# Gated attention over weighted mean and variance, then a quantised feed-forward layer

A Trainium2 kernel in raw Bass, and a series of changes to it. Each change is traced through the code, then its result is given.

The kernel handles two batches per tile on 128 partitions and keeps all tiles of `X`, `CTX`, `MEAN` and `VAR` in SBUF. For each tile the tensor engine projects queries, keys and values, forms eight score chunks over four PSUM banks, turns the normalised probabilities and weighs values and their squares into sums. The scalar engine takes exponentials and copies results out of PSUM, the vector engine does maxima, statistics and low-part splits, GpSimd does powers, products and subtractions, and the sync engine moves data. A second phase scales the context by the root of the variance, normalises again and multiplies by dequantised weights, two tiles at a time through buffers indexed by `i`. Every engine runs its own instruction stream, and counting semaphores with per-tile or per-chunk thresholds order them.

## The inputs

The reference program's inputs, by name, type and shape:

~~~text
x: float32 [16, 64, 512]
ctx_4096: float32 [16, 64, 512]
g_xattn: float32 [1]
g_ffn: float32 [1]
L0_xattn_Wq: float32 [64, 64]
L0_xattn_bq: float32 [64]
L0_xattn_Wk: float32 [64, 64]
L0_xattn_bk: float32 [64]
L0_xattn_Ws: float32 [64, 64]
L0_xattn_bs_: float32 [64]
L0_ffn_weight_q: int32 [512, 512]
L0_ffn_scales_and_zeros: float32 [4, 512, 2]
~~~

## The kernel

This version passes the check below.

~~~python
from contextlib import ExitStack
import concourse.bass as bass
from concourse import mybir
F32 = mybir.dt.float32
F32R = mybir.dt.float32r
I32 = mybir.dt.int32
ALU = mybir.AluOpType
ACT = mybir.ActivationFunctionType
AX_X = mybir.AxisListType.X
EPS = 1e-5
QUANT_ZERO = 8.0
P = 128
def gated_attention_ffn(nc, x, context, params, weight_q_t, scales_zeros, out):
    BATCHES, C, N = x.shape
    TILES = BATCHES // 2
    JC = N // P
    CHUNKS = 2 * JC
    GROUPS = weight_q_t.shape[0] // P
    AHEAD_S, AHEAD_E = 3, 2
    SBANKS = 4
    LAST = CHUNKS * TILES
    DMA = 16
    STACK = 6 * DMA
    assert 2 * C == P and N == 512 and CHUNKS % SBANKS == 0
    x_tiles = x.rearrange("(t b) c n -> t (b c) n", b=2)
    context_tiles = context.rearrange("(t b) c n -> t (b c) n", b=2)
    out_tiles = out.rearrange("(t b) c n -> t (b c) n", b=2)
    with ExitStack() as ctx:
        def sb(name, shape, dt=F32):
            return ctx.enter_context(nc.sbuf_tensor(name, shape, dt))
        def bank(name):
            return ctx.enter_context(nc.psum_tensor(name, [P, 512], F32))
        def sem(name):
            return ctx.enter_context(nc.semaphore(name))
        X = sb("X", [P, TILES, N])
        CTX = sb("CTX", [P, TILES, N])
        MEAN = sb("MEAN", [P, TILES, N])
        VAR = sb("VAR", [P, TILES, N])
        params_sb = sb("params_sb", [P, params.shape[1]])
        w_qk = params_sb[:, 0:2 * P].rearrange("p (w o) -> p w o", w=2)
        w_s = params_sb[:, 2 * P:3 * P]
        b_qk = params_sb[:, 3 * P:3 * P + 2]
        gates = params_sb[:, 3 * P + 2:3 * P + 4]
        b_s = params_sb[:, 3 * P + 4:3 * P + 4 + C]
        w_qk_hi = sb("w_qk_hi", [P, 2, P], F32R)
        w_qk_lo = sb("w_qk_lo", [P, 2, P], F32R)
        xn = sb("xn", [P, N])
        x_hi = sb("x_hi", [P, N], F32R)
        x_lo = sb("x_lo", [P, N], F32R)
        c_hi = sb("c_hi", [P, N], F32R)
        c_lo = sb("c_lo", [P, N], F32R)
        ctx_now = sb("ctx_now", [P, N])
        stats = sb("stats", [P, 2, 6])
        mean_var = sb("mean_var", [P, 2, 2])
        var_eps = sb("var_eps", [P, 2])
        rstd = sb("rstd", [P, 2])
        q_hi = sb("q_hi", [P, N], F32R)
        q_lo = sb("q_lo", [P, N], F32R)
        k_hi = sb("k_hi", [P, N], F32R)
        k_lo = sb("k_lo", [P, N], F32R)
        q_stack = [sb(f"q_stack{b}", [P, N], F32R) for b in range(2)]
        k_same = [sb(f"k_same{b}", [P, N], F32R) for b in range(2)]
        k_cross = [sb(f"k_cross{b}", [P, N], F32R) for b in range(2)]
        probs = [sb(f"probs{i}", [P, N]) for i in range(SBANKS)]
        neg_max = sb("neg_max", [P, CHUNKS])
        den = sb("den", [P, CHUNKS])
        rden = sb("rden", [P, CHUNKS])
        probs_t = [sb(f"probs_t{b}", [P, JC, N]) for b in range(2)]
        values = sb("values", [P, JC, 2, 2, C])
        mean_sq = sb("mean_sq", [P, N])
        ident = sb("ident", [P, P])
        power = sb("power", [P, 2])
        tanh_g = sb("tanh_g", [P, 2])
        w_int = sb("w_int", [P, GROUPS, N], I32)
        sz = sb("sz", [P, GROUPS, 2, N])
        w_deq = [sb(f"w_deq{i}", [P, N]) for i in range(2)]
        w_hi = sb("w_hi", [P, GROUPS, N], F32R)
        w_lo = sb("w_lo", [P, GROUPS, N], F32R)
        scaled = [sb(f"scaled{i}", [P, N]) for i in range(2)]
        stats2 = [sb(f"stats2{i}", [P, 6]) for i in range(2)]
        mean_var2 = [sb(f"mean_var2{i}", [P, 2]) for i in range(2)]
        var_eps2 = [sb(f"var_eps2{i}", [P, 1]) for i in range(2)]
        rstd2 = [sb(f"rstd2{i}", [P, 1]) for i in range(2)]
        neg_mean2 = [sb(f"neg_mean2{i}", [P, 1]) for i in range(2)]
        shift2 = [sb(f"shift2{i}", [P, 1]) for i in range(2)]
        y = [sb(f"y{i}", [P, N]) for i in range(2)]
        yt_hi = [sb(f"yt_hi{i}", [P, N], F32R) for i in range(2)]
        yt_lo = [sb(f"yt_lo{i}", [P, N], F32R) for i in range(2)]
        result = [sb(f"result{i}", [P, N]) for i in range(2)]
        score_bank = [bank(f"score_bank{i}") for i in range(SBANKS)]
        turn_bank = [bank(f"turn_bank{i}") for i in range(2)]
        pv_bank = bank("pv_bank")
        proj_bank = bank("proj_bank")
        params_loaded = sem("params_loaded")
        first_loaded = [[sem(f"first_{a}_loaded{i}") for a in ("x", "ctx")] for i in range(3)]
        tile_loaded = sem("tile_loaded")
        ffn_w_loaded = sem("ffn_w_loaded")
        ctx_now_loaded = sem("ctx_now_loaded")
        stacked = [sem(f"stacked{b}") for b in range(2)]
        stored = [sem(f"stored{i}") for i in range(2)]
        consts_ready = sem("consts_ready")
        ident_zeroed = sem("ident_zeroed")
        ident_ready = sem("ident_ready")
        w_hi_ready = sem("w_hi_ready")
        w_split = sem("w_split")
        gates_ready = sem("gates_ready")
        stats_done = sem("stats_done")
        mean_var_done = sem("mean_var_done")
        var_eps_done = sem("var_eps_done")
        rstd_done = sem("rstd_done")
        xn_done = sem("xn_done")
        ctxn_done = sem("ctxn_done")
        x_hi_done = sem("x_hi_done")
        c_hi_done = sem("c_hi_done")
        x_lo_done = sem("x_lo_done")
        c_lo_done = sem("c_lo_done")
        q_done = sem("q_done")
        k_done = sem("k_done")
        q_hi_done = sem("q_hi_done")
        k_hi_done = sem("k_hi_done")
        q_lo_done = sem("q_lo_done")
        k_lo_done = sem("k_lo_done")
        s_done = sem("s_done")
        s_kept = sem("s_kept")
        s_squared = sem("s_squared")
        scores_done = sem("scores_done")
        max_done = sem("max_done")
        exp_done = sem("exp_done")
        rden_done = sem("rden_done")
        probs_done = sem("probs_done")
        turned = sem("turned")
        turned_kept = sem("turned_kept")
        pv_done = sem("pv_done")
        sums_kept = sem("sums_kept")
        mean_squared = sem("mean_squared")
        var_done = sem("var_done")
        xm_done = sem("xm_done")
        relu_done = sem("relu_done")
        w_scaled = sem("w_scaled")
        w_deq_done = sem("w_deq_done")
        ffn_hi_done = sem("ffn_hi_done")
        ffn_lo_done = sem("ffn_lo_done")
        root_done = sem("root_done")
        scaled_done = sem("scaled_done")
        x2_done = sem("x2_done")
        stats2_done = sem("stats2_done")
        mean_var2_done = sem("mean_var2_done")
        var_eps2_done = sem("var_eps2_done")
        rstd2_done = sem("rstd2_done")
        shift2_done = sem("shift2_done")
        y_done = sem("y_done")
        y_turned = sem("y_turned")
        yt_hi_done = sem("yt_hi_done")
        yt_lo_done = sem("yt_lo_done")
        ffn_done = sem("ffn_done")
        result_done = sem("result_done")
        def tile_of(tensor, t):
            if isinstance(t, int):
                return tensor[:, t, :]
            return tensor[:, bass.ds(t, 1), :].rearrange("p a n -> p (a n)")
        def half_of(tensor, t, b):
            if isinstance(t, int):
                return tensor[C * b:C * b + C, t, :]
            return tensor[C * b:C * b + C, bass.ds(t, 1), :].rearrange("p a n -> p (a n)")
        def dram_tile(ap, t):
            if isinstance(t, int):
                return ap[t]
            return ap[bass.ds(t, 1)].rearrange("a p n -> p (a n)")
        def held(eng, count):
            return count if isinstance(count, int) else eng.to_reg(count)
        def bank_of(t, which):
            return pv_bank if which == 1 and is_first(t) else proj_bank
        def sums_bank(t, b):
            return proj_bank if isinstance(t, int) and (t, b) == (TILES - 1, 1) else pv_bank
        def over_tiles(eng, body):
            body(0)
            with eng.Fori(1, TILES - 2) as t:
                body(t)
            body(TILES - 2)
            body(TILES - 1)
        def is_first(t):
            return isinstance(t, int) and t == 0
        def has_next(t):
            return not isinstance(t, int) or t + 1 < TILES
        def has_second_next(t):
            return not isinstance(t, int) or t + 2 < TILES
        block = ctx.enter_context(nc.Block())
        @block.sync
        def _(sp):
            def load(t, x_loaded, ctx_loaded):
                sp.dma_start(tile_of(X, t), dram_tile(x_tiles, t)).then_inc(x_loaded, DMA)
                sp.dma_start(tile_of(CTX, t), dram_tile(context_tiles, t)).then_inc(ctx_loaded, DMA)
            def stack(b, *copies):
                for dst, half, src in copies:
                    sp.dma_start(dst[b][C * half:C * half + C, :].bitcast(F32),
                                 src[C * b:C * b + C, :].bitcast(F32)).then_inc(stacked[b], DMA)
            q_hi_copies, q_lo_copies = [(q_stack, 0, q_hi)], [(q_stack, 1, q_lo)]
            k_hi_copies, k_lo_copies = [(k_same, 0, k_hi), (k_cross, 1, k_hi)], [(k_same, 1, k_lo), (k_cross, 0, k_lo)]
            all_copies = q_hi_copies + q_lo_copies + k_hi_copies + k_lo_copies
            load(0, *first_loaded[0])
            sp.dma_start(params_sb[:, :], params).then_inc(params_loaded, DMA)
            load(1, *first_loaded[1])
            sp.wait_ge(q_hi_done, 1)
            stack(0, *q_hi_copies)
            sp.wait_ge(q_lo_done, 1)
            stack(0, *q_lo_copies)
            sp.wait_ge(k_hi_done, 1)
            stack(0, *k_hi_copies)
            sp.wait_ge(k_lo_done, 1)
            stack(0, *k_lo_copies)
            stack(1, *all_copies)
            load(2, *first_loaded[2])
            sp.dma_start(ctx_now[:, :], dram_tile(context_tiles, 0)).then_inc(ctx_now_loaded, DMA)
            def body(t):
                if not has_next(t):
                    return
                sp.wait_ge(q_lo_done, t + 2)
                sp.wait_ge(scores_done, CHUNKS * t + JC)
                stack(0, *q_hi_copies, *q_lo_copies)
                sp.wait_ge(k_hi_done, t + 2)
                stack(0, *k_hi_copies)
                sp.wait_ge(k_lo_done, t + 2)
                stack(0, *k_lo_copies)
                sp.wait_ge(s_done, t + 1)
                sp.dma_start(ctx_now[:, :], dram_tile(context_tiles, t + 1)).then_inc(ctx_now_loaded, DMA)
                sp.wait_ge(scores_done, CHUNKS * t + CHUNKS)
                stack(1, *all_copies)
            body(0)
            load(3, tile_loaded, tile_loaded)
            sp.dma_start(w_int[:, :, :], weight_q_t.rearrange("(g p) o -> p g o", p=P)).then_inc(ffn_w_loaded, DMA)
            for g in range(GROUPS):
                sp.dma_start(sz[:, g, :, :], scales_zeros[g].partition_broadcast(P)).then_inc(ffn_w_loaded, DMA)
            with sp.Fori(1, TILES - 4) as t:
                body(t)
                sp.wait_ge(tile_loaded, 2 * DMA * t)
                load(t + 3, tile_loaded, tile_loaded)
            for t in range(TILES - 4, TILES):
                body(t)
                if t + 3 < TILES:
                    sp.wait_ge(tile_loaded, 2 * DMA * t)
                    load(t + 3, tile_loaded, tile_loaded)
            sp.wait_ge(result_done, 1)
            sp.dma_start(dram_tile(out_tiles, 0), result[0][:, :]).then_inc(stored[0], DMA)
            sp.wait_ge(result_done, 2)
            sp.dma_start(dram_tile(out_tiles, 1), result[1][:, :]).then_inc(stored[1], DMA)
            with sp.Fori(2, TILES - 1, 2) as u:
                for i in range(2):
                    sp.wait_ge(result_done, u + i + 1)
                    sp.dma_start(dram_tile(out_tiles, u + i), result[i][:, :]).then_inc(stored[i], DMA)
            for i in range(2):
                sp.wait_ge(stored[i], DMA * TILES // 2)
        @block.tensor
        def _(pe):
            def project(t, which):
                hi, lo, hi_done, lo_done, done = (
                    (x_hi, x_lo, x_hi_done, x_lo_done, q_done), (c_hi, c_lo, c_hi_done, c_lo_done, k_done))[which]
                into = bank_of(t, which)
                pe.wait_ge(hi_done, t + 1)
                pe.wait_ge(lo_done, t + 1)
                pe.matmul(into[:, :], w_qk_hi[:, which, :], hi[:, :], start=True, stop=False)
                pe.matmul(into[:, :], w_qk_hi[:, which, :], lo[:, :], start=False, stop=False)
                pe.matmul(into[:, :], w_qk_lo[:, which, :], hi[:, :], start=False, stop=True).then_inc(done, 1)
            def scores(t, c):
                b, j = c // JC, c % JC
                if j == 0:
                    pe.wait_ge(stacked[b], STACK * (t + 1))
                if not (is_first(t) and c < SBANKS):
                    pe.wait_ge(exp_done, CHUNKS * t + c - SBANKS + 1)
                q_part = q_stack[b][:, P * j:P * j + P]
                pe.matmul(score_bank[c % SBANKS][:, :], q_part, k_same[b][:, :], start=True, stop=False)
                pe.matmul(score_bank[c % SBANKS][:, :], q_part, k_cross[b][:, :],
                          start=False, stop=True).then_inc(scores_done, 1)
            def turn(t, c):
                pe.wait_ge(probs_done, CHUNKS * t + c + 1)
                if not (is_first(t) and c < 2):
                    pe.wait_ge(turned_kept, CHUNKS * t + c - 1)
                for i in range(JC):
                    last = pe.transpose(turn_bank[c % 2][:, P * i:P * i + P],
                                        probs[c % SBANKS][:, P * i:P * i + P], ident[:, :])
                last.then_inc(turned, 1)
            def weigh(t, b, i):
                if i == 0:
                    pe.wait_ge(turned_kept, CHUNKS * t + JC * b + JC)
                    pe.wait_ge(s_squared, 2 * t + b + 1)
                    if sums_bank(t, b) is proj_bank:
                        pe.wait_ge(s_kept, 2 * t + 2)
                    elif not (is_first(t) and b == 0):
                        pe.wait_ge(sums_kept, 2 * (2 * t + b))
                mm = pe.matmul(sums_bank(t, b)[:, :], values[:, i, b, :, :].rearrange("p a c -> p (a c)"),
                               probs_t[b][:, i, :], start=(i == 0), stop=(i == JC - 1))
                if i == JC - 1:
                    mm.then_inc(pv_done, 1)
            def value_product(t):
                pe.wait_ge(ctx_now_loaded, DMA * (t + 1))
                k_tile = t + 1 if has_next(t) else t
                pe.wait_ge(k_hi_done, k_tile + 1)
                pe.wait_ge(k_lo_done, k_tile + 1)
                for i in range(JC):
                    last = pe.matmul(proj_bank[:, P * i:P * i + P], ctx_now[:, P * i:P * i + P], w_s,
                                     start=True, stop=True)
                last.then_inc(s_done, 1)
            pe.wait_ge(w_split, 1)
            project(0, 0)
            project(0, 1)
            for c in range(AHEAD_S):
                scores(0, c)
            pe.wait_ge(q_lo_done, 1)
            project(1, 0)
            pe.wait_ge(ident_ready, 1)
            def body(t):
                for c in range(CHUNKS):
                    if c + AHEAD_S < CHUNKS:
                        scores(t, c + AHEAD_S)
                    elif has_next(t):
                        scores(t + 1, c + AHEAD_S - CHUNKS)
                    if c == 7 and has_second_next(t):
                        pe.wait_ge(s_kept, 2 * t + 2)
                        project(t + 2, 0)
                    if c == 3 and not is_first(t):
                        weigh(t - 1, 1, 3)
                    if c == 7:
                        weigh(t, 0, 3)
                    turn(t, c)
                    if c == 0 and has_next(t):
                        pe.wait_ge(q_hi_done, t + 2)
                        pe.wait_ge(q_lo_done, t + 2)
                        project(t + 1, 1)
                    if c in (1, 2) and not is_first(t):
                        for i in ((0, 1), (2,))[c - 1]:
                            weigh(t - 1, 1, i)
                    if c in (5, 6):
                        for i in ((0, 1), (2,))[c - 5]:
                            weigh(t, 0, i)
                    if c == 2:
                        value_product(t)
            over_tiles(pe, body)
            for i in range(JC):
                weigh(TILES - 1, 1, i)
            def turn_y(u, i):
                pe.wait_ge(y_done, u + 1)
                if not (isinstance(u, int) and u < 2):
                    pe.wait_ge(yt_lo_done, u - 1)
                for g in range(GROUPS):
                    last = pe.transpose(score_bank[i][:, P * g:P * g + P], y[i][:, P * g:P * g + P], ident[:, :])
                last.then_inc(y_turned, 1)
            def feed_forward(u, i):
                pe.wait_ge(yt_hi_done, u + 1)
                pe.wait_ge(yt_lo_done, u + 1)
                if not (isinstance(u, int) and u < 2):
                    pe.wait_ge(result_done, u - 1)
                for g in range(GROUPS):
                    hi, lo = (a[i][:, P * g:P * g + P] for a in (yt_hi, yt_lo))
                    pe.matmul(score_bank[2 + i][:, :], hi, w_hi[:, g, :], start=(g == 0), stop=False)
                    pe.matmul(score_bank[2 + i][:, :], hi, w_lo[:, g, :], start=False, stop=False)
                    mm = pe.matmul(score_bank[2 + i][:, :], lo, w_hi[:, g, :], start=False,
                                   stop=(g == GROUPS - 1))
                mm.then_inc(ffn_done, 1)
            pe.wait_ge(exp_done, LAST)
            turn_y(0, 0)
            turn_y(1, 1)
            pe.wait_ge(ffn_hi_done, GROUPS)
            pe.wait_ge(ffn_lo_done, GROUPS)
            feed_forward(0, 0)
            def pair(u):
                turn_y(u, 0)
                feed_forward(u - 1, 1)
                turn_y(u + 1, 1)
                feed_forward(u, 0)
            pair(2)
            with pe.Fori(4, TILES - 1, 2) as u:
                pair(u)
            feed_forward(TILES - 1, 1)
        @block.scalar
        def _(act):
            def keep_hi(t, which):
                if which == 0:
                    act.wait_ge(q_done, t + 1)
                    if not is_first(t):
                        act.wait_ge(stacked[0], STACK * t)
                        act.wait_ge(stacked[1], STACK * t)
                    act.activation(q_hi[:, :], proj_bank[:, :], ACT.Identity,
                                   bias=b_qk[:, 0:1]).then_inc(q_hi_done, 1)
                else:
                    act.wait_ge(k_done, t + 1)
                    act.activation(k_hi[:, :], bank_of(t, 1)[:, :], ACT.Identity,
                                   bias=b_qk[:, 1:2]).then_inc(k_hi_done, 1)
            def exponentials(t, c):
                act.wait_ge(max_done, CHUNKS * t + c + 1)
                if not (is_first(t) and c < SBANKS):
                    act.wait_ge(turned, CHUNKS * t + c - SBANKS + 1)
                act.activation(probs[c % SBANKS][:, :], score_bank[c % SBANKS][:, :], ACT.Exp,
                               bias=neg_max[:, c:c + 1], accum_out=den[:, c:c + 1]).then_inc(exp_done, 1)
            def keep_turned(t, c):
                b, j = c // JC, c % JC
                act.wait_ge(turned, CHUNKS * t + c + 1)
                if j == 0 and not is_first(t):
                    act.wait_ge(pv_done, 2 * t + b - 1)
                act.copy(probs_t[b][:, :, P * j:P * j + P],
                         turn_bank[c % 2][:, :].rearrange("p (i n) -> p i n", i=JC)).then_inc(turned_kept, 1)
            def keep_sums(t, b):
                count = held(act, 2 * t + b + 1)
                act.wait_ge(params_loaded, DMA)
                act.wait_ge(pv_done, count)
                act.copy(half_of(MEAN, t, b), sums_bank(t, b)[0:C, :]).then_inc(sums_kept, 1)
                act.copy(half_of(VAR, t, b), sums_bank(t, b)[C:P, :]).then_inc(sums_kept, 1)
            def root(u):
                act.wait_ge(relu_done, u + 1)
                act.activation(tile_of(VAR, u), tile_of(VAR, u), ACT.Sqrt).then_inc(root_done, 1)
            act.wait_ge(params_loaded, DMA)
            act.activation(tanh_g[:, :], gates, ACT.Tanh).then_inc(gates_ready, 1)
            keep_hi(0, 0)
            keep_hi(0, 1)
            for c in range(AHEAD_E):
                exponentials(0, c)
            keep_hi(1, 0)
            def body(t):
                for c in range(CHUNKS):
                    if c == 1 and has_next(t):
                        keep_hi(t + 1, 1)
                    if c + AHEAD_E < CHUNKS:
                        exponentials(t, c + AHEAD_E)
                    elif has_next(t):
                        exponentials(t + 1, c + AHEAD_E - CHUNKS)
                    if c == 0 and not is_first(t):
                        keep_sums(t - 1, 0)
                    if c > 0:
                        keep_turned(t, c - 1)
                    elif not is_first(t):
                        keep_turned(t - 1, CHUNKS - 1)
                    if c == 4 and not is_first(t):
                        keep_sums(t - 1, 1)
                    if c == 7 and has_second_next(t):
                        keep_hi(t + 2, 0)
                    if c >= 6 and not has_next(t):
                        root(c - 6)
            over_tiles(act, body)
            keep_turned(TILES - 1, CHUNKS - 1)
            keep_sums(TILES - 1, 0)
            def keep_y_hi(u, i):
                act.wait_ge(y_turned, u + 1)
                if not (isinstance(u, int) and u < 2):
                    act.wait_ge(ffn_done, u - 1)
                act.copy(yt_hi[i][:, :], score_bank[i][:, :]).then_inc(yt_hi_done, 1)
            def normalise_y(u, i):
                count = held(act, u + 1)
                act.wait_ge(params_loaded, DMA)
                act.wait_ge(shift2_done, count)
                if not (isinstance(u, int) and u < 2):
                    act.wait_ge(y_turned, u - 1)
                act.activation(y[i][:, :], tile_of(X, u), ACT.Identity, bias=shift2[i][:, 0:1],
                               scale=rstd2[i][:, 0:1]).then_inc(y_done, 1)
            def pair(u):
                for i in range(2):
                    keep_y_hi(u - 2 + i, i)
                    normalise_y(u + i, i)
            for u in range(2, 4):
                root(u)
            normalise_y(0, 0)
            keep_sums(TILES - 1, 1)
            normalise_y(1, 1)
            with act.Fori(4, TILES - 2) as u:
                root(u)
            pair(2)
            root(TILES - 2)
            root(TILES - 1)
            with act.Fori(4, TILES - 1, 2) as u:
                pair(u)
            keep_y_hi(TILES - 2, 0)
            keep_y_hi(TILES - 1, 1)
        @block.vector
        def _(dve):
            def statistics(t):
                if isinstance(t, int) and t < 3:
                    dve.wait_ge(first_loaded[t][0], DMA)
                    dve.bn_stats(stats[:, 0, :], tile_of(X, t))
                    dve.wait_ge(first_loaded[t][1], DMA)
                else:
                    count = held(dve, 2 * DMA * (t - 2))
                    dve.wait_ge(params_loaded, DMA)
                    dve.wait_ge(tile_loaded, count)
                    dve.bn_stats(stats[:, 0, :], tile_of(X, t))
                dve.bn_stats(stats[:, 1, :], tile_of(CTX, t)).then_inc(stats_done, 1)
                count = held(dve, t + 1)
                dve.wait_ge(params_loaded, DMA)
                dve.wait_ge(stats_done, count)
                dve.bn_aggr(mean_var[:, 0, :], stats[:, 0, :])
                dve.bn_aggr(mean_var[:, 1, :], stats[:, 1, :]).then_inc(mean_var_done, 1)
                dve.wait_ge(mean_var_done, t + 1)
                dve.tensor_scalar(var_eps[:, 0:1], mean_var[:, 0, 1:2], 1.0 + EPS, EPS * EPS, ALU.mult, ALU.add)
                dve.tensor_scalar(var_eps[:, 1:2], mean_var[:, 1, 1:2], EPS, None,
                                  ALU.add).then_inc(var_eps_done, 1)
            def normalise(t, which):
                dve.wait_ge(rstd_done, t + 1)
                if which == 0:
                    if not is_first(t):
                        dve.wait_ge(x_lo_done, t)
                        dve.wait_ge(q_done, t)
                    dve.tensor_scalar(xn[:, :], tile_of(X, t), mean_var[:, 0, 0:1], rstd[:, 0:1],
                                      ALU.subtract, ALU.mult).then_inc(xn_done, 1)
                    dve.wait_ge(xn_done, t + 1)
                    dve.tensor_copy(x_hi[:, :], xn[:, :]).then_inc(x_hi_done, 1)
                else:
                    if not is_first(t):
                        dve.wait_ge(k_done, t)
                    dve.tensor_scalar(tile_of(CTX, t), tile_of(CTX, t), mean_var[:, 1, 0:1], rstd[:, 1:2],
                                      ALU.subtract, ALU.mult).then_inc(ctxn_done, 1)
                    count = held(dve, t + 1)
                    dve.wait_ge(params_loaded, DMA)
                    dve.wait_ge(ctxn_done, count)
                    dve.tensor_copy(c_hi[:, :], tile_of(CTX, t)).then_inc(c_hi_done, 1)
            def keep_lo(t, which):
                hi, lo, hi_done, lo_done = ((q_hi, q_lo, q_hi_done, q_lo_done),
                                            (k_hi, k_lo, k_hi_done, k_lo_done))[which]
                dve.wait_ge(hi_done, t + 1)
                dve.scalar_tensor_tensor(lo[:, :], bank_of(t, which)[:, :], b_qk[:, which:which + 1],
                                         hi[:, :].bitcast(F32), ALU.add, ALU.subtract).then_inc(lo_done, 1)
            def maximum(t, c):
                dve.wait_ge(scores_done, CHUNKS * t + c + 1)
                dve.tensor_reduce(neg_max[:, c:c + 1], score_bank[c % SBANKS][:, :], AX_X, ALU.max,
                                  negate=True).then_inc(max_done, 1)
            def reciprocal(t, c):
                dve.wait_ge(exp_done, CHUNKS * t + c + 1)
                dve.reciprocal(rden[:, c:c + 1], den[:, c:c + 1]).then_inc(rden_done, 1)
            def with_mean(t):
                dve.wait_ge(sums_kept, 4 * (t + 1))
                dve.scalar_tensor_tensor(tile_of(X, t), tile_of(MEAN, t), tanh_g[:, 0:1], tile_of(X, t),
                                         ALU.mult, ALU.add).then_inc(xm_done, 1)
            def square_mean(t):
                if not is_first(t):
                    dve.wait_ge(var_done, t)
                dve.tensor_tensor(mean_sq[:, :], tile_of(MEAN, t), tile_of(MEAN, t),
                                  ALU.mult).then_inc(mean_squared, 1)
            def variance(t):
                dve.wait_ge(mean_squared, t + 1)
                dve.tensor_tensor(tile_of(VAR, t), tile_of(VAR, t), mean_sq[:, :],
                                  ALU.subtract).then_inc(var_done, 1)
            def relu(t):
                dve.wait_ge(var_done, t + 1)
                dve.tensor_scalar(tile_of(VAR, t), tile_of(VAR, t), 0.0, None, ALU.max).then_inc(relu_done, 1)
            def keep_values(t, b):
                dve.wait_ge(s_done, t + 1)
                if b == 1 and not is_first(t):
                    dve.wait_ge(pv_done, 2 * t)
                dve.tensor_tensor(values[:, :, b, 0, :],
                                  proj_bank[:, :].rearrange("p (i b c) -> p i b c", b=2, c=C)[:, :, b, :],
                                  b_s.unsqueeze(1).broadcast_to([P, JC, C]),
                                  ALU.add).then_inc(s_kept, 1)
            def after_attention(u, i):
                dve.wait_ge(scaled_done, u + 1)
                dve.scalar_tensor_tensor(tile_of(X, u), scaled[i][:, :], tanh_g[:, 0:1], tile_of(X, u),
                                         ALU.mult, ALU.add).then_inc(x2_done, 1)
                count = held(dve, u + 1)
                dve.wait_ge(params_loaded, DMA)
                dve.wait_ge(x2_done, count)
                dve.bn_stats(stats2[i][:, :], tile_of(X, u)).then_inc(stats2_done, 1)
                count = held(dve, u + 1)
                dve.wait_ge(params_loaded, DMA)
                dve.wait_ge(stats2_done, count)
                dve.bn_aggr(mean_var2[i][:, :], stats2[i][:, :]).then_inc(mean_var2_done, 1)
                dve.wait_ge(mean_var2_done, u + 1)
                if not (isinstance(u, int) and u < 2):
                    dve.wait_ge(shift2_done, u - 1)
                dve.tensor_scalar(neg_mean2[i][:, :], mean_var2[i][:, 0:1], -1.0, None, ALU.mult)
                dve.tensor_scalar(var_eps2[i][:, :], mean_var2[i][:, 1:2], EPS, None,
                                  ALU.add).then_inc(var_eps2_done, 1)
            def scale_weights(g):
                if g >= 2:
                    dve.wait_ge(ffn_lo_done, g - 1)
                else:
                    dve.wait_ge(ffn_w_loaded, (1 + GROUPS) * DMA)
                dve.scalar_tensor_tensor(w_deq[g % 2][:, :], w_int[:, g, :], -QUANT_ZERO, sz[:, g, 0, :],
                                         ALU.add, ALU.mult).then_inc(w_scaled, 1)
            def weights_hi(g):
                dve.wait_ge(w_deq_done, g + 1)
                dve.tensor_copy(w_hi[:, g, :], w_deq[g % 2][:, :]).then_inc(ffn_hi_done, 1)
            statistics(0)
            dve.wait_ge(params_loaded, DMA)
            dve.tensor_copy(w_qk_hi[:, :, :], w_qk).then_inc(w_hi_ready, 1)
            dve.wait_ge(w_hi_ready, 1)
            dve.tensor_tensor(w_qk_lo[:, :, :], w_qk, w_qk_hi[:, :, :].bitcast(F32),
                              ALU.subtract).then_inc(w_split, 1)
            normalise(0, 0)
            normalise(0, 1)
            keep_lo(0, 0)
            keep_lo(0, 1)
            statistics(1)
            normalise(1, 0)
            normalise(1, 1)
            dve.wait_ge(gates_ready, 1)
            for c in range(AHEAD_S):
                maximum(0, c)
                if c > 0:
                    reciprocal(0, c - 1)
            keep_lo(1, 0)
            def body(t):
                for c in range(CHUNKS):
                    if c + AHEAD_S < CHUNKS:
                        maximum(t, c + AHEAD_S)
                    elif has_next(t):
                        maximum(t + 1, c + AHEAD_S - CHUNKS)
                    if c + AHEAD_E < CHUNKS:
                        reciprocal(t, c + AHEAD_E)
                    elif has_next(t):
                        reciprocal(t + 1, c + AHEAD_E - CHUNKS)
                    if c == 1 and has_next(t):
                        keep_lo(t + 1, 1)
                    if not is_first(t):
                        if c == 5:
                            with_mean(t - 1)
                            square_mean(t - 1)
                        if c == 6:
                            variance(t - 1)
                        if c == 7:
                            relu(t - 1)
                    if c == 3:
                        keep_values(t, 0)
                    if c == 4:
                        keep_values(t, 1)
                    if has_second_next(t):
                        if c == 2:
                            statistics(t + 2)
                        if c == 4:
                            normalise(t + 2, 0)
                        if c == 6:
                            normalise(t + 2, 1)
                        if c == 7:
                            keep_lo(t + 2, 0)
                    else:
                        g = (t - TILES + 2) * (GROUPS // 2)
                        late = 3 * (t - TILES + 2)
                        if c == 0:
                            scale_weights(g)
                        if c == 1:
                            weights_hi(g)
                        if c == 5 - late:
                            scale_weights(g + 1)
                        if c == 6 - late:
                            weights_hi(g + 1)
            over_tiles(dve, body)
            after_attention(0, 0)
            after_attention(1, 1)
            def keep_y_lo(u, i):
                dve.wait_ge(yt_hi_done, u + 1)
                dve.tensor_tensor(yt_lo[i][:, :], score_bank[i][:, :], yt_hi[i][:, :].bitcast(F32),
                                  ALU.subtract).then_inc(yt_lo_done, 1)
            def add_ffn(u, i):
                dve.wait_ge(ffn_done, u + 1)
                if not (isinstance(u, int) and u < 2):
                    dve.wait_ge(stored[i], DMA // 2 * (u - i))
                dve.scalar_tensor_tensor(result[i][:, :], score_bank[2 + i][:, :], tanh_g[:, 1:2],
                                         tile_of(X, u), ALU.mult, ALU.add).then_inc(result_done, 1)
            def step(u, i):
                keep_y_lo(u, i)
                if u == 0:
                    with_mean(TILES - 1)
                    square_mean(TILES - 1)
                if u + 2 < TILES:
                    after_attention(u + 2, i)
                if u == 1:
                    variance(TILES - 1)
                    relu(TILES - 1)
                if u > 0:
                    add_ffn(u - 1, 1 - i)
            for u in range(TILES):
                step(u, u % 2)
            add_ffn(TILES - 1, 1)
        @block.gpsimd
        def _(pool):
            def inverse_deviation(t):
                pool.wait_ge(var_eps_done, t + 1)
                pool.tensor_tensor(rstd[:, :], var_eps[:, :], power[:, :], ALU.pow).then_inc(rstd_done, 1)
            def split_lo(t, which):
                whole, hi, lo, hi_done, lo_done, used = (
                    (xn[:, :], x_hi, x_lo, x_hi_done, x_lo_done, q_done),
                    (tile_of(CTX, t), c_hi, c_lo, c_hi_done, c_lo_done, k_done))[which]
                pool.wait_ge(hi_done, t + 1)
                if not is_first(t):
                    pool.wait_ge(used, t)
                pool.tensor_tensor(lo[:, :], whole, hi[:, :].bitcast(F32), ALU.subtract).then_inc(lo_done, 1)
            def normalise_probs(t, c):
                count = held(pool, CHUNKS * t + c + 1)
                pool.wait_ge(ident_ready, 1)
                pool.wait_ge(rden_done, count)
                pool.tensor_scalar(probs[c % SBANKS][:, :], probs[c % SBANKS][:, :], rden[:, c:c + 1], 1.0,
                                   ALU.mult, ALU.mult).then_inc(probs_done, 1)
            def square_values(t, b):
                pool.wait_ge(s_kept, 2 * t + b + 1)
                pool.tensor_tensor(values[:, :, b, 1, :], values[:, :, b, 0, :], values[:, :, b, 0, :],
                                   ALU.mult).then_inc(s_squared, 1)
            def dequantise(g):
                pool.wait_ge(w_scaled, g + 1)
                pool.tensor_tensor(w_deq[g % 2][:, :], w_deq[g % 2][:, :], sz[:, g, 1, :],
                                   ALU.add).then_inc(w_deq_done, 1)
            def weights_lo(g):
                pool.wait_ge(ffn_hi_done, g + 1)
                pool.tensor_tensor(w_lo[:, g, :], w_deq[g % 2][:, :], w_hi[:, g, :].bitcast(F32),
                                   ALU.subtract).then_inc(ffn_lo_done, 1)
            pool.memset(ident[:, :], 0.0).then_inc(ident_zeroed, 1)
            pool.memset(power[:, :], -0.5).then_inc(consts_ready, 1)
            pool.wait_ge(ident_zeroed, 1)
            pool.affine_select(out=ident[:, :], in_=ident[:, :], compare_op=ALU.not_equal, fill=1.0, base=0,
                               pattern=[[-1, P]], channel_multiplier=1).then_inc(ident_ready, 1)
            pool.wait_ge(consts_ready, 1)
            inverse_deviation(0)
            split_lo(0, 0)
            split_lo(0, 1)
            inverse_deviation(1)
            split_lo(1, 0)
            split_lo(1, 1)
            for c in range(AHEAD_E):
                normalise_probs(0, c)
            def body(t):
                for c in range(CHUNKS):
                    if c + AHEAD_E < CHUNKS:
                        normalise_probs(t, c + AHEAD_E)
                    elif has_next(t):
                        normalise_probs(t + 1, c + AHEAD_E - CHUNKS)
                    if c == 3:
                        square_values(t, 0)
                    if c == 4:
                        square_values(t, 1)
                    if has_second_next(t):
                        if c == 2:
                            inverse_deviation(t + 2)
                        if c == 5:
                            split_lo(t + 2, 0)
                        if c == 6:
                            split_lo(t + 2, 1)
                    else:
                        g = (t - TILES + 2) * (GROUPS // 2)
                        late = 3 * (t - TILES + 2)
                        if c == 0:
                            dequantise(g)
                        if c == 1:
                            weights_lo(g)
                        if c == 5 - late:
                            dequantise(g + 1)
                        if c == 6 - late:
                            weights_lo(g + 1)
            over_tiles(pool, body)
            def scale_context(u, i):
                pool.wait_ge(root_done, u + 1)
                if not (isinstance(u, int) and u < 2):
                    pool.wait_ge(x2_done, u - 1)
                pool.tensor_tensor(scaled[i][:, :], tile_of(CTX, u), tile_of(VAR, u),
                                   ALU.mult).then_inc(scaled_done, 1)
            def inverse_deviation2(u, i):
                pool.wait_ge(var_eps2_done, u + 1)
                if not (isinstance(u, int) and u < 2):
                    pool.wait_ge(y_done, u - 1)
                pool.tensor_tensor(rstd2[i][:, :], var_eps2[i][:, :], power[:, 0:1],
                                   ALU.pow).then_inc(rstd2_done, 1)
                pool.wait_ge(rstd2_done, u + 1)
                pool.tensor_tensor(shift2[i][:, :], neg_mean2[i][:, :], rstd2[i][:, :],
                                   ALU.mult).then_inc(shift2_done, 1)
            scale_context(0, 0)
            scale_context(1, 1)
            inverse_deviation2(0, 0)
            inverse_deviation2(1, 1)
            with pool.Fori(2, TILES - 1, 2) as u:
                for i in range(2):
                    scale_context(u + i, i)
                for i in range(2):
                    inverse_deviation2(u + i, i)
def kernel(**inputs):
    import numpy as np
    import concourse.bacc as bacc
    from concourse.bass_utils import run_bass_kernel_spmd as run
    def laid(name, order=None):
        a = np.asarray(inputs[name])
        return np.ascontiguousarray(a if order is None else a.transpose(order))
    C = inputs["L0_xattn_Wq"].shape[0]
    params = np.zeros((P, 3 * P + 4 + C), np.float32)
    for half in range(2):
        rows = slice(C * half, C * half + C)
        for n, name in enumerate(("L0_xattn_Wq", "L0_xattn_Wk", "L0_xattn_Ws")):
            params[rows, P * n + C * half:P * n + C * half + C] = laid(name, (1, 0))
        for n, name in enumerate(("L0_xattn_bq", "L0_xattn_bk")):
            params[rows, 3 * P + n] = laid(name)
    for n, name in enumerate(("g_xattn", "g_ffn")):
        params[:, 3 * P + 2 + n] = laid(name)
    params[:, 3 * P + 4:] = laid("L0_xattn_bs_")
    arrays = {
        "x": laid("x"),
        "context": laid("ctx_4096"),
        "params": params,
        "weight_q_t": laid("L0_ffn_weight_q", (1, 0)),
        "scales_zeros": laid("L0_ffn_scales_and_zeros", (0, 2, 1)),
    }
    nc = bacc.Bacc("TRN2", target_bir_lowering=False, num_devices=1)
    args = [nc.dram_tensor(f"in_{n}", a.shape, mybir.dt.from_np(a.dtype), kind="ExternalInput").ap()
            for n, a in arrays.items()]
    out = nc.dram_tensor("out_0", arrays["x"].shape, F32, kind="ExternalOutput").ap()
    gated_attention_ffn(nc, *args, out)
    r = run(nc, [{f"in_{n}": a for n, a in arrays.items()}], core_ids=[0])
    return r.results[0]["out_0"]
~~~

## The check

Each version is built for the chip and then run in the instruction-level simulator with its race detector on. The run must end, and the outputs must be finite and agree with the reference within bounds. A version can fail by a data race (a PSUM bank conflict among them), a semaphore race, a deadlock, NaN or inf, wrong values, a read of memory that it has not written, or a refusal by the build. The simulator fills memory that was never written with NaN and refuses most reads of bytes that still belong to an earlier tile.

## Change 1, to the kernel above

~~~diff
--- before.py
+++ after.py
@@ -436,6 +436,7 @@
             over_tiles(act, body)
             keep_turned(TILES - 1, CHUNKS - 1)
             keep_sums(TILES - 1, 0)
+            keep_sums(TILES - 1, 1)
             def keep_y_hi(u, i):
                 act.wait_ge(y_turned, u + 1)
                 if not (isinstance(u, int) and u < 2):
~~~

The change adds a call `keep_sums(TILES - 1, 1)` on the scalar engine directly after `keep_sums(TILES - 1, 0)`, while the call between `normalise_y(0, 0)` and `normalise_y(1, 1)` stays. Two things are to be checked: whether every scalar write to the last tile of `MEAN` and `VAR` is ordered against the vector engine's accesses there, and whether each `sums_kept` threshold matches the copies it stands for.

The vector engine first touches the last tile of `MEAN` in `with_mean(TILES - 1)`, behind `keep_y_lo(0, 0)`. That waits for `yt_hi_done`, raised by `keep_y_hi(0, 0)` in `pair(2)`, which stands behind both calls in the scalar queue, strict FIFO by the Trainium skill's page "PSUM — Partial Sum Buffer". `sums_kept` rises four times per tile, so it reaches `4 * TILES` with the new call and `4 * TILES + 2` with the old one. `with_mean` waits for `4 * TILES`, so the last pair goes uncounted.

The two calls remain to be held against each other. Both write the same half of `MEAN`. The second waits for `pv_done` of `2 * TILES`, already met for the first. In the scalar queue that count reaches back only to `turned_kept` of `CHUNKS * TILES`, raised ahead of all these copies. Between the calls, `root(2)` and `root(3)` wait for early `relu_done` counts, and `normalise_y(0, 0)` waits for `shift2_done`, which reaches back to `root(1)`.

No wait covers the first copy, so the second write to `MEAN` is a data race. A chip would not be harmed, since both copies carry the same values.

Verdict: it fails with a data race.

Result: the version failed with a data race.

~~~text
RaceCondition: Single-core race (core 0)
WRITE(MEAN) without proper synchronization with prior op WRITE(MEAN) which is Activation instruction #178, but this WRITE is only synchronized with Activation instructions through #175.
Prior Instruction I-1184 : ACT TensorCopy wait:S[pv_done]>=16 out=[dt.float32@MEAN_set+265728:[[4096, 64], [1, 512]]] in=[dt.float32@proj_bank_set:[[512, 64], [1, 512]]]  update:S[sums_kept]++1
Current Instruction I-1195 : ACT TensorCopy wait:S[pv_done]>=16 out=[dt.float32@MEAN_set+265728:[[4096, 64], [1, 512]]] in=[dt.float32@proj_bank_set:[[512, 64], [1, 512]]]  update:S[sums_kept]++1
~~~

## Change 2, to the kernel above

~~~diff
--- before.py
+++ after.py
@@ -147,7 +147,6 @@
         mean_var2_done = sem("mean_var2_done")
         var_eps2_done = sem("var_eps2_done")
         rstd2_done = sem("rstd2_done")
-        shift2_done = sem("shift2_done")
         y_done = sem("y_done")
         y_turned = sem("y_turned")
         yt_hi_done = sem("yt_hi_done")
@@ -423,12 +422,12 @@
                         exponentials(t + 1, c + AHEAD_E - CHUNKS)
                     if c == 0 and not is_first(t):
                         keep_sums(t - 1, 0)
+                    if c == 4 and not is_first(t):
+                        keep_sums(t - 1, 1)
                     if c > 0:
                         keep_turned(t, c - 1)
                     elif not is_first(t):
                         keep_turned(t - 1, CHUNKS - 1)
-                    if c == 4 and not is_first(t):
-                        keep_sums(t - 1, 1)
                     if c == 7 and has_second_next(t):
                         keep_hi(t + 2, 0)
                     if c >= 6 and not has_next(t):
@@ -436,33 +435,18 @@
             over_tiles(act, body)
             keep_turned(TILES - 1, CHUNKS - 1)
             keep_sums(TILES - 1, 0)
+            keep_sums(TILES - 1, 1)
             def keep_y_hi(u, i):
                 act.wait_ge(y_turned, u + 1)
                 if not (isinstance(u, int) and u < 2):
                     act.wait_ge(ffn_done, u - 1)
                 act.copy(yt_hi[i][:, :], score_bank[i][:, :]).then_inc(yt_hi_done, 1)
-            def normalise_y(u, i):
-                count = held(act, u + 1)
-                act.wait_ge(params_loaded, DMA)
-                act.wait_ge(shift2_done, count)
-                if not (isinstance(u, int) and u < 2):
-                    act.wait_ge(y_turned, u - 1)
-                act.activation(y[i][:, :], tile_of(X, u), ACT.Identity, bias=shift2[i][:, 0:1],
-                               scale=rstd2[i][:, 0:1]).then_inc(y_done, 1)
             def pair(u):
-                for i in range(2):
-                    keep_y_hi(u - 2 + i, i)
-                    normalise_y(u + i, i)
-            for u in range(2, 4):
                 root(u)
-            normalise_y(0, 0)
-            keep_sums(TILES - 1, 1)
-            normalise_y(1, 1)
-            with act.Fori(4, TILES - 2) as u:
-                root(u)
+                keep_y_hi(u - 2, 0)
+                root(u + 1)
+                keep_y_hi(u - 1, 1)
             pair(2)
-            root(TILES - 2)
-            root(TILES - 1)
             with act.Fori(4, TILES - 1, 2) as u:
                 pair(u)
             keep_y_hi(TILES - 2, 0)
@@ -558,11 +542,14 @@
                 dve.wait_ge(stats2_done, count)
                 dve.bn_aggr(mean_var2[i][:, :], stats2[i][:, :]).then_inc(mean_var2_done, 1)
                 dve.wait_ge(mean_var2_done, u + 1)
-                if not (isinstance(u, int) and u < 2):
-                    dve.wait_ge(shift2_done, u - 1)
-                dve.tensor_scalar(neg_mean2[i][:, :], mean_var2[i][:, 0:1], -1.0, None, ALU.mult)
                 dve.tensor_scalar(var_eps2[i][:, :], mean_var2[i][:, 1:2], EPS, None,
                                   ALU.add).then_inc(var_eps2_done, 1)
+            def normalise_y(u, i):
+                dve.wait_ge(rstd2_done, u + 1)
+                if not (isinstance(u, int) and u < 2):
+                    dve.wait_ge(y_turned, u - 1)
+                dve.tensor_scalar(y[i][:, :], tile_of(X, u), mean_var2[i][:, 0:1], rstd2[i][:, :],
+                                  ALU.subtract, ALU.mult).then_inc(y_done, 1)
             def scale_weights(g):
                 if g >= 2:
                     dve.wait_ge(ffn_lo_done, g - 1)
@@ -639,6 +626,12 @@
             over_tiles(dve, body)
             after_attention(0, 0)
             after_attention(1, 1)
+            normalise_y(0, 0)
+            normalise_y(1, 1)
+            with_mean(TILES - 1)
+            square_mean(TILES - 1)
+            variance(TILES - 1)
+            relu(TILES - 1)
             def keep_y_lo(u, i):
                 dve.wait_ge(yt_hi_done, u + 1)
                 dve.tensor_tensor(yt_lo[i][:, :], score_bank[i][:, :], yt_hi[i][:, :].bitcast(F32),
@@ -651,16 +644,12 @@
                                          tile_of(X, u), ALU.mult, ALU.add).then_inc(result_done, 1)
             def step(u, i):
                 keep_y_lo(u, i)
-                if u == 0:
-                    with_mean(TILES - 1)
-                    square_mean(TILES - 1)
                 if u + 2 < TILES:
                     after_attention(u + 2, i)
-                if u == 1:
-                    variance(TILES - 1)
-                    relu(TILES - 1)
                 if u > 0:
                     add_ffn(u - 1, 1 - i)
+                if u + 2 < TILES:
+                    normalise_y(u + 2, i)
             for u in range(TILES):
                 step(u, u % 2)
             add_ffn(TILES - 1, 1)
@@ -750,9 +739,6 @@
                     pool.wait_ge(y_done, u - 1)
                 pool.tensor_tensor(rstd2[i][:, :], var_eps2[i][:, :], power[:, 0:1],
                                    ALU.pow).then_inc(rstd2_done, 1)
-                pool.wait_ge(rstd2_done, u + 1)
-                pool.tensor_tensor(shift2[i][:, :], neg_mean2[i][:, :], rstd2[i][:, :],
-                                   ALU.mult).then_inc(shift2_done, 1)
             scale_context(0, 0)
             scale_context(1, 1)
             inverse_deviation2(0, 0)
~~~

The change moves `normalise_y` from scalar to vector, drops the `shift2` computation and `shift2_done`, and reorders `keep_sums`, `root` and the last tile's statistics. Two things are to be checked: whether `mean_var2`, `var_eps2` and `rstd2` are rewritten only after their last readers finish, and whether the waits in `step`, `pair`, `scale_context` and `turn_y` can all be met in the new order.

`mean_var2[i]` is read last by `normalise_y(u, i)` and rewritten in `after_attention(u + 2, i)`, behind `keep_y_lo(u, i)`. That needs `yt_hi_done`, then `y_turned`, then `y_done` of `u + 1`, raised by that same `normalise_y`. `var_eps2[i]` is read by `inverse_deviation2(u, i)`, whose `rstd2_done` the vector engine awaits in `normalise_y(u, i)`. `rstd2[i]` is rewritten behind `pool.wait_ge(y_done, u - 1)`, after `normalise_y(u - 2, i)`.

In `body`, `keep_sums(t - 1, 1)` needs `weigh(t - 1, 1, 3)`, which the tensor engine issues ahead of `turn(t, 3)`, so it may stand before `keep_turned(t, 3)`. Both `keep_sums` calls for the last tile need `pv_done`, besides the long-met `params_loaded`, so `sums_kept` reaches `4 * TILES` and `relu(TILES - 1)` runs before the loop. Every `root` then finds its `relu_done`.

`y_done` stands at 2 before `step(0, 0)`, and `step(u, i)` ends with `normalise_y(u + 2, i)`. For even `u` that needs `scale_context(u + 3, 1)`, hence `root(u + 3)`, which follows `keep_y_hi(u, 0)` and so `turn_y(u, 0)`, asking `y_done` of `u + 1`, given two steps earlier or ahead of the loop. `add_ffn(u - 1, 1 - i)` needs a `feed_forward` behind `turn_y(u, i)`, with the same count. `scale_context` asks `x2_done` from two tiles back. Every wait looks backward.

Verdict: it passes the check.

Result: the version passed the check.

## Change 3, on top of change 2

~~~diff
--- before.py
+++ after.py
@@ -81,8 +81,6 @@
         mean_var2 = [sb(f"mean_var2{i}", [P, 2]) for i in range(2)]
         var_eps2 = [sb(f"var_eps2{i}", [P, 1]) for i in range(2)]
         rstd2 = [sb(f"rstd2{i}", [P, 1]) for i in range(2)]
-        neg_mean2 = [sb(f"neg_mean2{i}", [P, 1]) for i in range(2)]
-        shift2 = [sb(f"shift2{i}", [P, 1]) for i in range(2)]
         y = [sb(f"y{i}", [P, N]) for i in range(2)]
         yt_hi = [sb(f"yt_hi{i}", [P, N], F32R) for i in range(2)]
         yt_lo = [sb(f"yt_lo{i}", [P, N], F32R) for i in range(2)]
@@ -644,12 +642,16 @@
                                          tile_of(X, u), ALU.mult, ALU.add).then_inc(result_done, 1)
             def step(u, i):
                 keep_y_lo(u, i)
+                if u == 0:
+                    with_mean(TILES - 1)
+                    square_mean(TILES - 1)
                 if u + 2 < TILES:
                     after_attention(u + 2, i)
+                if u == 1:
+                    variance(TILES - 1)
+                    relu(TILES - 1)
                 if u > 0:
                     add_ffn(u - 1, 1 - i)
-                if u + 2 < TILES:
-                    normalise_y(u + 2, i)
             for u in range(TILES):
                 step(u, u % 2)
             add_ffn(TILES - 1, 1)
~~~

The change deletes `neg_mean2` and `shift2`, removes `normalise_y(u + 2, i)` from `step`, and places `with_mean`, `square_mean`, `variance` and `relu` for the last tile in `step`. Two things are to be checked: whether the last tile's `X` and `VAR` receive each update exactly once, and whether `y_done` reaches every count that `turn_y` and `inverse_deviation2` wait for.

Ahead of the loop the vector engine still calls `with_mean`, `square_mean`, `variance` and `relu` for `TILES - 1`, and `step` calls them again at `u` of 0 and 1. The last tile of `X` therefore gains its gated mean twice, and `VAR` loses `mean_sq` twice. `y_done` is raised only by `normalise_y`, which now runs for tiles 0 and 1 and leaves the count at 2, while `turn_y(2, 0)` waits for 3.

The repeated update breaks first. Earlier tiles bring `var_done` to `TILES - 1`, and the call ahead of the loop brings it to `TILES`. In `step(1, 1)` the second `variance(TILES - 1)` writes `VAR`. The next instruction, `relu(TILES - 1)`, waits for `var_done` of `TILES`, a count met before that write was issued.

So `relu` reads `VAR` with nothing ordering it behind the write. The Trainium skill's page "VectorE: DVE Perf Modes" states that the drain does not make a same-engine read-after-write safe. Everything up to this line needs no more than `y_done` of 2, so the stall at `turn_y(2, 0)` cannot keep the vector engine from reaching the data race.

Verdict: it fails with a data race.

Result: the version failed with a data race.

~~~text
RaceCondition: Single-core race (core 0)
READ(VAR) without proper synchronization with prior op WRITE(VAR) which is DVE instruction #305, but this READ is only synchronized with DVE instructions through #303.
Prior Instruction I-1660 : DVE TensorTensor wait:S[mean_squared]>=8 out=[dt.float32@VAR_set+3584:[[4096, 128], [1, 512]]] in=[dt.float32@VAR_set+3584:[[4096, 128], [1, 512]], dt.float32@mean_sq_set:[[512, 128], [1, 512]]] op=AluOpType.subtract  update:S[var_done]++1
[cut]
~~~
